# A change to a kernel

A Trainium2 kernel in Tile. Each change is traced through the code before it is run; then its result is given, and at the end why.

## The inputs

From the reference program:

~~~python
kernel_name = 'mk_perceiver_d2_seqx_r2_9e5c8c'
~~~

The reference program's inputs, by name, type and shape:

~~~text
x: float32 [8, 64, 512]
ctx_1024: float32 [8, 1601, 512]
mask_BxS2_bf1: bool [8, 1601]
L0_xattn_Wq: float32 [1024, 512]
L0_xattn_Wkv: float32 [2048, 512]
L0_xattn_Wout: float32 [512, 1024]
L0_xattn_b_out: float32 [512]
L0_attn_q_w: float32 [1024, 512]
L0_attn_k_w: float32 [256, 512]
L0_attn_v_w: float32 [256, 512]
L0_attn_o_w: float32 [512, 1024]
L0_attn_dw_r: float32 [512, 1, 7]
L0_attn_pw_r: float32 [512, 512]
L0_attn_dw_i: float32 [512, 1, 7]
L0_attn_pw_i: float32 [512, 512]
L0_attn_gate_w: float32 [512, 512]
L0_attn_alpha_raw: float32 [1]
L0_ffn_W_proj: float32 [512, 512]
L0_ffn_b_proj: float32 [512]
L0_ffn_W_gate: float32 [512, 8]
L0_ffn_W1: float32 [8, 512, 2048]
L0_ffn_b1: float32 [8, 2048]
L0_ffn_ln1_g: float32 [8, 2048]
L0_ffn_ln1_b: float32 [8, 2048]
L0_ffn_W2: float32 [8, 2048, 512]
L0_ffn_b2: float32 [8, 512]
L0_ffn_ln_g: float32 [512]
L0_ffn_ln_b: float32 [512]
L1_xattn_Wq: float32 [512, 512]
L1_xattn_bq: float32 [512]
L1_xattn_Wk: float32 [512, 512]
L1_xattn_bk: float32 [512]
L1_xattn_Wv: float32 [512, 512]
L1_xattn_bv: float32 [512]
L1_xattn_Wp: float32 [512, 512]
L1_xattn_bp: float32 [512]
L1_xattn_q_gamma: float32 [32]
L1_xattn_q_beta: float32 [32]
L1_xattn_k_gamma: float32 [32]
L1_xattn_k_beta: float32 [32]
L1_attn_Wq: float32 [512, 512]
L1_attn_Wk: float32 [512, 512]
L1_attn_Wv: float32 [512, 512]
L1_attn_u: float32 [16, 32]
L1_attn_v: float32 [16, 32]
L1_attn_Wo: float32 [512, 512]
L1_attn_bo: float32 [512]
L1_ffn_w1: float32 [2048, 512]
L1_ffn_b1: float32 [2048]
L1_ffn_w2: float32 [512, 2048]
L1_ffn_b2: float32 [512]
~~~

## The kernel

This version passes the check below. Parts that the changes do not touch are left out, as marked.

~~~python
from contextlib import ExitStack
import numpy as np
import concourse.bass as bass
import concourse.tile as tile
from concourse import mybir
from concourse.bass import ds, ts
from concourse.masks import make_identity
F32 = mybir.dt.float32
BF16 = mybir.dt.bfloat16
U8 = mybir.dt.uint8
AF = mybir.ActivationFunctionType
ALU = mybir.AluOpType
AX = mybir.AxisListType
PSUM = bass.MemoryType.PSUM
DRAM = bass.MemoryType.DRAM
P = 128
B, S, D = 8, 64, 512
# ... lines 18 to 20 left out
KT = [(k, min(P, NKV - k)) for k in range(0, NKV, P)]
KC = [(k, min(512, NKV - k)) for k in range(0, NKV, 512)]
NG = 8
FMAX = float(np.finfo(np.float32).max)
EPS = 1e-5
MAGIC = 1.5 * 2.0**23
class Ctx:
    def __init__(self, tc, pool):
        self.tc = tc
        self.nc = nc = tc.nc
        self.turn = 0
        self.ident = pool.tile([P, P], F32, tag="ident", name="ident")
        make_identity(nc, self.ident)
        self.nhalf = pool.tile([P, 16], F32, tag="nhalf", name="nhalf")
        nc.gpsimd.memset(self.nhalf, -0.5)
# ... lines 36 to 41 left out
    def rsqrt(self, out, in_, scale, eps, tmp):
        self.nc.vector.tensor_scalar(tmp, in_, scale, eps, ALU.mult, ALU.add)
        self.nc.gpsimd.tensor_tensor(out, tmp, self.nhalf[:, : out.shape[-1]], ALU.pow)
    def layernorm(self, pool, x, out):
# ... lines 46 to 54 left out
        for t in range(NT):
            nc.vector.tensor_scalar(
                out[:, t, :], x[:, t, :], mv[:, t, 0:1], rstd[:, t : t + 1], ALU.subtract, ALU.mult
# ... lines 58 to 65 left out
def bcast_rows(ap, n=P):
    return ap.unsqueeze(0).partition_broadcast(n) if ap.ndim == 1 else ap.partition_broadcast(n)
MASKED = -(2.0**126)
H2 = P // 2
NK = len(KT)
TAIL, LAST = KT[-1][1], NK - 1
HALF = NG // 2 * P
QH = HALF // 2
NPAIR = LAST // 2
# ... lines 75 to 82 left out
def l0_xattn(K, x, d, ternary):
    tc, nc = K.tc, K.nc
    with ExitStack() as es:
        wp = es.enter_context(tc.tile_pool(name="a_w", bufs=1))
        cp = es.enter_context(tc.tile_pool(name="a_ctx", bufs=NPAIR))
        dp = es.enter_context(tc.tile_pool(name="a_d", bufs=1, space=DRAM))
        ps_x = es.enter_context(tc.tile_pool(name="a_ps_x", bufs=2, space=PSUM))
        ps_y = es.enter_context(tc.tile_pool(name="a_ps_y", bufs=2, space=PSUM))
        ps_z = es.enter_context(tc.tile_pool(name="a_ps_z", bufs=2, space=PSUM))
# ... lines 92 to 94 left out
        ones = wp.tile([P, H2], F32, tag="ones", name="ones")
        nc.gpsimd.memset(ones, 1.0)
        ctxT_tail = wp.tile([P, DC, P], F32, tag="ctxT_tail", name="ctxT_tail")
        nc.gpsimd.memset(ctxT_tail, 0.0)
        ctx_tail = wp.tile([P, D], F32, tag="ctx_tail", name="ctx_tail")
        bias = wp.tile([P, B, NK], F32, tag="bias", name="bias")
        qk_all = dp.tile([B, P, DC, NG, 2, S], F32, tag="qk_all", name="qk_all")
# ... lines 102 to 106 left out
        def load_columns(b):
            pairs = []
            for i in range(NPAIR):
                q = cp.tile([P, 7, QH], F32, tag="pair", name="ctxT")
                for j in range(2):
                    nc.sync.dma_start(
                        q[:, ds(2 * j, 2), :].rearrange("p h (c n) -> p (h c) n", n=P),
                        d["ctxT"][b, :, ts(2 * i + j, P)].rearrange("(c p) n -> p c n", p=P),
                    )
                Quarters.left(nc, q)
                pairs.append(q)
            return pairs
        def load_rows(b):
            pairs = []
            for i in range(NPAIR):
                q = cp.tile([P, 7, QH], F32, tag="pair", name="ctx")
                for j in range(2):
                    nc.sync.dma_start(
                        q[:, 0:4, :].rearrange("p (h j) n -> p j h n", j=2)[:, j],
                        d["ctx"][b, ts(2 * i + j, P), :].rearrange("p (h n) -> p h n", n=QH),
                    )
                Quarters.left(nc, q)
                pairs.append(q)
            return pairs
        def load_tails(b):
            nc.sync.dma_start(
                ctxT_tail[:, :, :TAIL], d["ctxT"][b, :, LAST * P :].rearrange("(c p) n -> p c n", p=P)
            )
            nc.sync.dma_start(ctx_tail[:TAIL], d["ctx"][b, LAST * P :, :])
        def right_of(qk):
            t = wp.tile([P, 4, 2, QH], F32, tag="qt", name="qt")
            b11, b12 = qk[:, 0:2, :QH], qk[:, 0:2, QH:]
            b21, b22 = qk[:, 2:4, :QH], qk[:, 2:4, QH:]
            nc.gpsimd.tensor_sub(t[:, 0], b12, b11)
            nc.gpsimd.tensor_sub(t[:, 1], b22, t[:, 0])
            nc.gpsimd.tensor_sub(t[:, 2], b22, b12)
            nc.gpsimd.tensor_sub(t[:, 3], b21, t[:, 1])
            return t
        def queries_of(b, half):
            qk = wp.tile([P, DC, HALF], F32, tag="qk", name="qk")
            nc.sync.dma_start(
                qk.rearrange("p c n -> p c n"),
                qk_all[b, :, :, ts(half, NG // 2)].rearrange("p c g h q -> p c (g h q)"),
            )
            return qk, right_of(qk)
        with tc.tile_pool(name="a_q", bufs=1) as qp, tc.tile_pool(name="a_st", bufs=3) as stp:
            wqT = qp.tile([P, DC, 1024], F32, tag="wqT", name="wqT")
            wk = qp.tile([P, NG, D], F32, tag="wk", name="wk")
            xn = qp.tile([P, NT, D], F32, tag="xn", name="xn")
            xnT = qp.tile([P, DC, B * S], F32, tag="xnT", name="xnT")
            qT = qp.tile([P, NG, B * S], F32, tag="qT", name="qT")
# ... lines 158 to 161 left out
            m8 = qp.tile([B * NK, P], U8, tag="m8", name="m8")
            m32 = qp.tile([B * NK, P], F32, tag="m32", name="m32")
            nc.gpsimd.memset(m8, 0)
            for b in range(B):
                nc.scalar.dma_start(
                    m8[b * NK : b * NK + LAST, :], d["mask"][b, : LAST * P].rearrange("(k p) -> k p", p=P)
                )
                nc.scalar.dma_start(m8[b * NK + LAST : (b + 1) * NK, :TAIL], d["mask"][b : b + 1, LAST * P :])
            load_tails(0)
            ctxT = load_columns(0)
# ... lines 172 to 175 left out
            for g in range(NG):
                ps = bank([P, B * S], "q_ps")
                for c in range(DC):
                    nc.tensor.matmul(ps, lhsT=wqT[:, c, ts(g, P)], rhs=xnT[:, c, :], start=c == 0, stop=c == DC - 1)
                nc.scalar.mul(qT[:, g, :], ps, 64**-0.5)
            qk = wp.tile([P, DC, HALF], F32, tag="qk", name="qk")
            for g in range(0, NG, 2):
                for c in range(DC):
                    stage = stp.tile([P, B, 2, 2, S], F32, tag="stage", name="stage")
                    for i in range(2):
                        pair = [bank([P, B, S], "qk_ps") for _ in range(2)]
                        for h in range(2):
                            nc.tensor.matmul(
                                pair[h].rearrange("p b q -> p (b q)"),
                                lhsT=wk[ds(h * H2, H2), g + i, ts(c, P)],
                                rhs=qT[ds(h * H2, H2), g + i, :],
# ... lines 192 to 194 left out
                        for h in range(2):
                            K.copy(stage[:, :, i, h, :], pair[h])
                    if g < NG // 2:
                        nc.gpsimd.tensor_copy(
                            qk[:, c, ds(g * P, 2 * P)], stage[:, 0].rearrange("p g h q -> p (g h q)")
                        )
                    b0 = 1 if g < NG // 2 else 0
                    nc.sync.dma_start(
                        qk_all[b0:, :, c, g : g + 2].rearrange("b p g h q -> p b (g h q)"),
                        stage[:, b0:].rearrange("p b g h q -> p b (g h q)"),
                    )
            now = qk, right_of(qk)
            nc.vector.tensor_copy(m32, m8)
            ps = ps_m.tile([P, B * NK], F32, tag="mm", name="m_ps")
            nc.tensor.transpose(ps, m32, K.ident[: B * NK, : B * NK])
            nc.vector.tensor_scalar(
                bias.rearrange("p b k -> p (b k)"), ps, 1.0, -MASKED, ALU.subtract, ALU.mult
            )
            for t in range(NT):
                nc.vector.tensor_add(x[:, t, :], x[:, t, :], bo)
# ... lines 215 to 229 stand in the diff
            def add(self, mul, take):
                x_, y_, z_ = (
                    pool.tile([P, HALF], F32, tag=tag, name=f"{tag}_ps")[:, :QH]
                    for pool, tag in ((ps_x, "x"), (ps_y, "y"), (ps_z, "z"))
                )
                p1 = tp.tile([P, QH], F32, tag="p1", name="p1")
                u2 = tp.tile([P, QH], F32, tag="u2", name="u2")
                p5 = tp.tile([P, QH], F32, tag="p5", name="p5")
                mul(x_, 1, True)
                take.p1(p1, x_)
                self.seventh()
                mul(z_, 5, True)
                take.p5(p5, z_)
                mul(y_, 2, True)
                take.c11(y_, p1)
                self.fourth()
                mul(x_, 6, False)
                take.u2(u2, x_)
                mul(z_, 3, False)
                take.c12(z_, u2)
                self.before = mul, take, x_, p5
            def seventh(self):
                if self.before:
                    mul, take, x_, p5 = self.before
                    mul(x_, 7, False)
                    take.c22(x_, p5)
            def fourth(self):
                if self.before:
                    mul, take, x_, _ = self.before
                    mul(x_, 4, False)
                    take.c21(x_)
                self.before = None
            def end(self):
# ... lines 263 to 270 stand in the diff
            p1 = u2 = p5 = keep
            def sum(self, j, n, ps, other):
                nc.vector.scalar_tensor_tensor(
                    self.s[:, self.k + j, ts(n, QH)], ps, self.bias[j], other, ALU.add, ALU.add
                )
            def c11(self, ps, p1):
                self.sum(0, 0, ps, p1)
            def c12(self, ps, u2):
                self.sum(0, 1, ps, u2)
            def c22(self, ps, p5):
# ... lines 281 to 289 stand in the diff
            }
            ps = ps_m.tile([P, HALF], F32, tag="mm", name="s_ps")
            for c in range(DC):
                nc.tensor.matmul(ps, lhsT=ctxT_tail[:, c, :], rhs=qk[:, c, :], start=c == 0, stop=c == DC - 1)
            nc.scalar.activation(s[:, LAST, :], ps, AF.Identity, bias=bias[:, b, LAST : LAST + 1], scale=1.0)
            run = Run()
            for i in range(NPAIR):
                def mul(ps, n, start, i=i):
                    for e in range(2):
                        nc.tensor.matmul(
                            ps,
                            lhsT=ctxT[i][:, Quarters.LEFT[n], ts(e, P)],
                            rhs=right[n][:, e, :],
                            start=start and e == 0,
# ... lines 304 to 324 stand in the diff
            top = tp.tile([P, 4], F32, tag="top", name="top")
            nc.vector.tensor_reduce(top, ps, AX.X, ALU.max)
            ps = ps_m.tile([P, HALF], F32, tag="mm", name="top_ps")
            for i in range(4):
# ... lines 329 to 343 stand in the diff
            def of(self, h, n):
                return self.a[:, 2 * h + self.m, ts(n, QH)]
            def keep(self, out, ps, h, n):
                if self.first:
                    nc.scalar.copy(out, ps)
                else:
                    nc.vector.tensor_add(out, ps, self.of(h, n))
# ... lines 351 to 354 left out
            def p5(self, out, ps):
                if self.first:
                    w = ps_m.tile([P, HALF], F32, tag="mm", name="w_ps")[:, :QH]
# ... lines 358 to 362 left out
            def c11(self, ps, p1):
                if self.first:
                    self.tail(ps, 0, 0, False)
                nc.vector.tensor_add(self.of(0, 0), ps, p1)
            def c12(self, ps, u2):
                if self.first:
                    self.tail(ps, 0, 1, False)
                nc.vector.tensor_add(self.of(0, 1), ps, u2)
            def c22(self, ps, p5):
                nc.vector.tensor_add(self.of(1, 1), ps, p5)
            def c21(self, ps):
                if self.first:
                    self.tail(ps, 1, 0, False)
# ... lines 376 to 395 stand in the diff
                            nc.tensor.matmul(
                                ps,
                                lhsT=ctx[pair][:, Quarters.LEFT[n], ts(m, P)],
                                rhs=right[n][:, i, :],
                                start=start and i == 0,
                                stop=i == 2,
                                skip_group_check=not start,
                            )
                    def tail(ps, h, n, start, m=m):
                        nc.tensor.matmul(
                            ps,
                            lhsT=ctx_tail[:TAIL, ts(2 * h + m, P)],
                            rhs=s[:TAIL, LAST, ts(n, QH)],
                            start=start,
                            stop=True,
                            skip_group_check=not start,
                        )
                    run.add(mul, Mixed(a, m, part == 0, tail))
# ... lines 414 to 426 stand in the diff
            for g in range(NG // 2):
                for c in range(DC):
                    for h in range(2):
                        nc.tensor.matmul(
                            ps[ds(h * H2, H2), g, :],
                            lhsT=wvT[:, c, ds((half * (NG // 2) + g) * P + h * H2, H2)],
                            rhs=a5[:, c, g, h, :],
                            start=c == 0,
                            stop=c == DC - 1,
                        )
            nc.vector.tensor_mul(o[:, ts(half, NG // 2)], ps, rs)
# ... lines 438 to 444 stand in the diff
                    g = h * (NG // 2) + i
                    nc.tensor.matmul(
# ... lines 447 to 475 stand in the diff
PADL = NHIGH + KS - 1
def fourier_constants():
    n = np.arange(S)
    f = np.arange(S // 2 + 1)
    ang = 2 * np.pi * ((f[:, None] * n[None, :]) % S) / S
    fwd = np.stack([np.cos(ang), -np.sin(ang)])
# ... lines 482 to 488 left out
    for b in range(2):
        at = slice(b * NHIGH, (b + 1) * NHIGH)
        for part in range(2):
            conv[b, :, part, b, KS - 1 :] = fwd[part, NLOW:].T
            high[b, :, part, at] = fwd[part, NLOW:].T
            ihigh[part, at, b, :] = inv[part, NLOW:]
            mean[b, :, part, at] = 1.0 / S
    low = np.zeros((B, S, B, 2, NLOW))
    ilow = np.zeros((B, 2, NLOW, B, S))
    for b in range(B):
        for part in range(2):
            low[b, :, b, part] = fwd[part, :NLOW].T
            ilow[b, part, :, b] = inv[part, :NLOW]
    group = np.arange(64) // NLOW
    apart = np.where(group[:, None] == group[None, :], 0.0, -FMAX)
    f32 = {
# ... lines 505 to 509 left out
        "c_ilow": ilow.reshape(64, B * S),
# ... lines 511 to 513 left out
def l0_attn(K, x, d, after_loads):
    tc, nc = K.tc, K.nc
    with ExitStack() as es:
        wp = es.enter_context(tc.tile_pool(name="b_w", bufs=1))
# ... lines 518 to 540 left out
        nc.sync.dma_start(raw, d["L0a_alpha"].unsqueeze(0).partition_broadcast(64))
# ... lines 542 to 545 left out
        ps = pm.tile([P, D], F32, tag="mm", name="xl_ps")
# ... lines 547 to 550 left out
        ps = pm.tile([P, DC, 64], F32, tag="mm", name="xlT_ps")
# ... lines 552 to 557 left out
        qb = bp.tile([P, NG, P], F32, tag="qb", name="qb")
        nc.gpsimd.memset(qb, 0.0)
        ps = pm.tile([P, NG, 64], F32, tag="mm", name="q_ps")
        for g in range(NG):
# ... lines 562 to 565 left out
        for h in range(2):
            r = ds(64 * h, 64)
            nc.scalar.mul(qb[r, :, ds(64 * h, 64)], ps[r], 64**-0.5)
        kT = bp.tile([P, 4, 64], F32, tag="kT", name="kT")
        ps = pm.tile([P, 4, 64], F32, tag="mm", name="k_ps")
# ... lines 571 to 577 left out
        ps = pm.tile([P, 256], F32, tag="mm", name="v_ps")
# ... lines 579 to 595 left out
        s = bp.tile([P, NG, 64], F32, tag="s", name="s")
        ps = pm.tile([P, NG, 64], F32, tag="mm", name="s_ps")
        for g in range(NG):
            nc.tensor.matmul(ps[:, g, :], lhsT=qb[:, g, :], rhs=kT[:, g // 2, :], start=True, stop=True)
        nc.vector.tensor_add(s, ps, apart.unsqueeze(1).to_broadcast([P, NG, 64]))
        rs = softmax_rows(K, rp, s)
        p = pairs_attend(
            K, bp, pm, s, rs, [v[:, ds(64 * (g // 2), 64)] for g in range(NG)], 64, shared=True
        )
        pT = bp.tile([P, 4, P], F32, tag="pT", name="pT")
        ps = pm.tile([P, 4, P], F32, tag="mm", name="pT_ps")
# ... lines 607 to 610 left out
        nc.vector.tensor_scalar(alpha[:, 1:2], alpha[:, 0:1], -1.0, 1.0, ALU.mult, ALU.add)
        fused = bp.tile([64, D], F32, tag="fused", name="fused")
        nc.vector.tensor_scalar_mul(fused, xl, alpha[:, 1:2])
        ps = pm.tile([P, D], F32, tag="mm", name="a_ps")
        for n in range(8):
            nc.tensor.matmul(
                ps[:64],
                lhsT=pT[:, n // 2, ds(64 * (n % 2), 64)],
# ... lines 619 to 622 left out
        nc.vector.scalar_tensor_tensor(fused, ps[:64], alpha[:, 0:1], fused, ALU.mult, ALU.add)
        z = bp.tile([P, DC, NT, 2, 64], F32, tag="z", name="z")
        nc.gpsimd.memset(z, 0.0)
        for c in range(DC):
            for part in range(2):
                y = rp.tile([P, B, NHIGH], F32, tag="y", name="y")
                src = xc[:, c, part].rearrange("p t b l -> p (t b) l")
                for j in range(KS):
                    w = dw[:, c, part, j : j + 1]
                    if j == 0:
                        nc.vector.tensor_scalar_mul(y, src[:, :, ds(j, NHIGH)], w)
                    else:
                        nc.vector.scalar_tensor_tensor(y, src[:, :, ds(j, NHIGH)], w, y, ALU.mult, ALU.add)
                nc.scalar.activation(
                    z[:, c, :, part, : 2 * NHIGH], y.rearrange("p (t b) l -> p t (b l)", b=2), AF.Gelu
# ... lines 638 to 683 left out
        ps = psum.tile([P, 4, P], F32, tag="mm", name="pa_t")
# ... lines 685 to 688 left out
    ps = psum.tile([P, NG, 64], F32, tag="mm", name="pa_ps")
# ... lines 690 to 693 left out
def own_heads(K, o, ps, rs, e, shared=False):
# ... lines 695 to 713 left out
class Experts:
    MORE = 2
    def __init__(self, K, pool, d):
        self.K, self.pool, self.d = K, pool, d
        self.more = None
        self.held = {}
# ... lines 720 to 735 left out
        self.held[e] = w1, w2
def l0_ffn(K, x, d, experts):
    tc, nc = K.tc, K.nc
    with ExitStack() as es:
        wp = es.enter_context(tc.tile_pool(name="c_w", bufs=1))
        bp = es.enter_context(tc.tile_pool(name="c_b", bufs=1))
        lp = es.enter_context(tc.tile_pool(name="c_l", bufs=2))
        experts.more = es.enter_context(tc.tile_pool(name="c_m", bufs=experts.MORE))
        ph = es.enter_context(tc.tile_pool(name="c_psh", bufs=4, space=PSUM))
        pt = es.enter_context(tc.tile_pool(name="c_pst", bufs=2, space=PSUM))
# ... lines 746 to 752 left out
        before = weight("c_before", [P, P], d["c_before"])
        slot = weight("c_slot", [P, P], d["c_slot"])
# ... lines 755 to 760 left out
        ones = wp.tile([P, P], F32, tag="ones", name="ones")
# ... lines 762 to 765 left out
        with tc.tile_pool(name="c_q", bufs=1) as qp:
# ... lines 767 to 787 left out
            top = qp.tile([P, NT], F32, tag="top", name="top")
# ... lines 789 to 836 left out
        class Hidden:
            def __init__(self, e, got):
                self.e, (self.tok, self.b1, self.b2) = e, got
                self.w1, self.w2 = experts.held.pop(e)
                self.h = rp.tile([P, HID], F32, tag="h", name="h")
                self.st = rp.tile([P, 4, 6], F32, tag="st", name="st")
                self.hT = rp.tile([P, 16, CAP], F32, tag="hT", name="hT")
# ... lines 844 to 859 left out
            def turn(self, n):
                ps = pt.tile([P, 4, CAP], F32, tag="t", name="hT_ps")
                for i in range(4):
                    f = 4 * n + i
                    nc.tensor.transpose(ps[:, i, :], self.h[:, ts(f, P)], K.ident)
                    nc.scalar.activation(
                        self.hT[:, f, :], ps[:, i, :], AF.Gelu,
                        bias=be1[:, self.e, f : f + 1], scale=g1[:, self.e, f : f + 1],
# ... lines 868 to 876 left out
        now, after = Hidden(0, gather(0)), gather(1)
# ... lines 878 to 880 left out
        for e in range(E_):
# ... lines 882 to 894 left out
            now = then
# ... lines 896 to 931 left out
def l1_xattn(K, x, d):
    tc, nc = K.tc, K.nc
    NK = len(KT)
    with ExitStack() as es:
        wp = es.enter_context(tc.tile_pool(name="d_w", bufs=1))
        cp = es.enter_context(tc.tile_pool(name="d_c", bufs=5))
        rp = es.enter_context(tc.tile_pool(name="d_r", bufs=3))
        ps_s = es.enter_context(tc.tile_pool(name="d_ps_s", bufs=3, space=PSUM))
# ... lines 940 to 950 left out
            t = cp.tile([P, DC, CK[-1][1]], F32, tag="ctxT", name="ctxT")
# ... lines 952 to 956 left out
        ctxT = [load(0, i) for i in range(4)]
# ... lines 958 to 962 left out
        wo = chunked(wp, "L1x_Wp")
# ... lines 964 to 967 left out
        ones = wp.tile([P, 64], F32, tag="ones", name="ones")
# ... lines 969 to 983 left out
        ps = ps_t.tile([P, DC], F32, tag="t", name="bk_ps")
        nc.tensor.matmul(ps, lhsT=center, rhs=bk, start=True, stop=True)
        nc.vector.tensor_copy(bk, ps)
        def project_keys(ctxT, c, r):
            sums = None
            for i, (k0, n) in enumerate(CK):
# ... lines 990 to 997 left out
                if i % 2 == 0:
                    sums = [sq]
# ... lines 1000 to 1011 left out
                rows = last_sums if g else rp.tile([P, 384], F32, tag="sums", name="sums", bufs=2)
# ... lines 1013 to 1035 left out
        ps = ps_m.tile([P, D], F32, tag="mm", name="bo_ps")
# ... lines 1037 to 1041 left out
        with tc.tile_pool(name="d_q", bufs=1) as qp, tc.tile_pool(name="d_l", bufs=2) as lp:
# ... lines 1043 to 1072 left out
        tp = es.enter_context(tc.tile_pool(name="d_t", bufs=2))
# ... lines 1074 to 1083 left out
        def scores(b, c, r):
            s = sp.tile([P, 2, NK, P], F32, tag="s", name="s")
            for k0 in range(0, NK, 4):
                n = min(4, NK - k0)
                pair = [ps_s.tile([P, 4, P], F32, tag="s", name="s_ps") for _ in range(2)]
                for i in range(n):
                    for j in range(2):
                        rows = ds(64 * j, 64)
                        nc.tensor.matmul(
                            pair[j][:, i, :],
                            lhsT=kT[c][rows, ts(k0 + i, P)],
                            rhs=qb[rows, c, b].rearrange("p h q -> p (h q)"),
                            start=True,
                            stop=True,
                        )
                for j in range(2):
                    out = s[:, j, ds(k0, n), :].rearrange("p k (h q) -> p k h q", h=2)
                    in_ = pair[j][:, :n, :].rearrange("p k (h q) -> p k h q", h=2)
                    by = r[:, ds(k0, n), ds(2 * j, 2)].unsqueeze(3).to_broadcast([P, n, 2, S])
                    if k0 + n < NK:
                        nc.vector.tensor_mul(out, in_, by)
                    else:
                        nc.vector.scalar_tensor_tensor(out, in_, past[:, 0:1], by, ALU.add, ALU.mult)
            return s
        def fold(s, op, out):
            t = tp.tile([P, 2, 6, P], F32, tag="fold", name="fold", bufs=1)
            nc.vector.tensor_tensor(t, s[:, :, 0:6, :], s[:, :, 6:12, :], op)
            nc.vector.tensor_tensor(t[:, :, 0:3, :], t[:, :, 0:3, :], t[:, :, 3:6, :], op)
            nc.vector.tensor_tensor(out, t[:, :, 0, :], t[:, :, 1, :], op)
            nc.vector.tensor_tensor(t[:, :, 3, :], t[:, :, 2, :], s[:, :, 12, :], op)
            nc.vector.tensor_tensor(out, out, t[:, :, 3, :], op)
        def softmax(s):
            m = tp.tile([P, 2, P], F32, tag="m", name="m")
            fold(s, ALU.max, m)
            ps = ps_t.tile([P, 2, P], F32, tag="t", name="m_ps")
            for j in range(2):
                nc.tensor.transpose(ps[:, j, :], m[:, j, :], K.ident)
            top = tp.tile([P, 2], F32, tag="top", name="top")
            nc.vector.tensor_reduce(top, ps, AX.X, ALU.max)
            ps = ps_t.tile([P, 2, P], F32, tag="t", name="top_ps")
            for j in range(2):
                nc.tensor.matmul(
                    ps[:, j, :], lhsT=top[:, j : j + 1].to_broadcast([P, P]), rhs=K.ident, start=True, stop=True
                )
            for j in range(2):
                nc.vector.tensor_sub(s[:, j], s[:, j], ps[:, j, :].unsqueeze(1).to_broadcast([P, NK, P]))
                nc.scalar.activation(s[:, j], s[:, j], AF.Exp)
            total = tp.tile([P, 2, P], F32, tag="total", name="total")
            fold(s, ALU.add, total)
            return total
        def attend(c, s, total, acc, rs):
            for k in range(NK):
                for j in range(2):
                    nc.tensor.matmul(
                        acc[ds(64 * j, 64), c, :],
                        lhsT=v[:, k, ds(c * P + 64 * j, 64)],
                        rhs=s[:, j, k, :],
                        start=k == 0,
                        stop=k == NK - 1,
                    )
            ps = ps_t.tile([P, P], F32, tag="t", name="sum_ps")
            for j in range(2):
                nc.tensor.matmul(ps[ds(64 * j, 64)], lhsT=ones, rhs=total[:, j, :], start=True, stop=True)
            nc.vector.reciprocal(rs[:, c, :], ps)
        def project_out(t, oT):
            ps = ps_m.tile([P, D], F32, tag="mm", name="out_ps")
            for c in range(DC):
                nc.tensor.matmul(
                    ps,
                    lhsT=oT[:, c].rearrange("p b q -> p (b q)"),
                    rhs=wo[:, c, :],
                    start=c == 0,
                    stop=c == DC - 1,
                )
            nc.vector.tensor_add(x[:, t, :], x[:, t, :], ps)
        oT = None
        for b in range(B):
            more = b + 1 < B
# ... lines 1162 to 1165 left out
            s, total = [None] * DC, [None] * DC
# ... lines 1167 to 1200 left out
            if b % 2 == 0:
                oT = tp.tile([P, DC, 2, S], F32, tag="oT", name="oT", bufs=1)
            for i in range(4):
                r, own = ds(DH * i, DH), ds(64 * (i % 2), 64)
                nc.vector.tensor_mul(oT[r, :, b % 2, :], acc[r, :, own], rs[r, :, own])
            ctxT, r_of = after, r_next
        project_out(NT - 1, oT)
# ... lines 1208 to 1213 left out
def l1_attn(K, x, d, while_shifting):
    tc, nc = K.tc, K.nc
    with ExitStack() as es:
        wp = es.enter_context(tc.tile_pool(name="e_w", bufs=1))
# ... lines 1218 to 1220 left out
        qp = tc.tile_pool(name="e_q", bufs=1)
# ... lines 1222 to 1231 left out
        wk, wv, wo = chunked("L1a_Wk"), chunked("L1a_Wv"), chunked("L1a_Wo")
        bo = weight("L1a_bo", [P, D], bcast_rows(d["L1a_bo"]))
        shift = dp.tile([B, 2, DC, 2, S * (S + 1)], F32, tag="shift", name="shift")
        xT = wp.tile([P, DC, B * S], F32, tag="xT", name="xT")
        qu = wp.tile([P, DC, B, 2, S], F32, tag="qu", name="qu")
        qv = q_pool.tile([P, DC, B, 2, S], F32, tag="qv", name="qv")
# ... lines 1238 to 1244 left out
        for c in range(DC):
            ps = pm.tile([P, B * S], F32, tag="mm", name="q_ps")
            for i in range(DC):
                nc.tensor.matmul(ps, lhsT=wq[:, i, ts(c, P)], rhs=xT[:, i, :], start=i == 0, stop=i == DC - 1)
            for i in range(4):
                r = ds(DH * i, DH)
                q = ps[r].rearrange("p (b q) -> p b q", b=B)
                nc.scalar.activation(
                    qv[r, c, :, i % 2, :], q, AF.Identity, bias=uvs[r, 1, c : c + 1], scale=DH**-0.5
                )
                nc.vector.tensor_scalar(
                    qu[r, c, :, i % 2, :], q, uv[r, 0, c : c + 1], DH**-0.5, ALU.add, ALU.mult
                )
        def of_pairs(t, qb, rhs, name):
            halves = [pm.tile([P, DC, 2, S], F32, tag="mm", name=name) for _ in range(2)]
            for c in range(DC):
                for b in range(2):
                    for j in range(2):
                        r = ds(64 * j, 64)
# ... lines 1264 to 1271 left out
        for t in range(NT):
# ... lines 1273 to 1277 left out
            for b in range(2):
                for h in range(2):
                    nc.sync.dma_start(
                        shift[2 * t + b, :, :, h, :].rearrange("j c (q k) -> q (j c) k", k=S + 1),
                        y[ds(64 * h, 64), :, :, b, :].rearrange("q j c k -> q (j c) k"),
# ... lines 1283 to 1286 left out
        kT = bp.tile([P, DC, B * S], F32, tag="kT", name="kT")
        v = bp.tile([P, NT, D], F32, tag="v", name="v")
        shifted = []
        for t in range(NT):
            z = bp.tile([P, 2, 2, DC, S], F32, tag=f"z{t}", name=f"z{t}")
            for b in range(2):
                for h in range(2):
                    nc.sync.dma_start(
                        z[ds(64 * h, 64), b].rearrange("q j c k -> q (j c) k"),
                        shift[2 * t + b, :, :, h, S:].rearrange("j c (q k) -> q (j c) k", k=S),
                    )
            shifted.append(z)
        for c in range(DC):
            ps = pm.tile([P, B * S], F32, tag="mm", name="k_ps")
# ... lines 1301 to 1308 left out
        def probabilities(t):
            z = shifted[t].rearrange("p b j c k -> p j c b k")
            p = rp.tile([P, 2, DC, 2, S], F32, tag="p", name="p")
            halves = of_pairs(t, qu, lambda r, c, b: kT[r, c, ds(b * S, S)], "s_ps")
# ... lines 1313 to 1316 left out
            wide = m.unsqueeze(2).to_broadcast([P, 16, S])
            nc.vector.tensor_reduce(m, rows, AX.X, ALU.max)
            nc.vector.tensor_sub(rows, rows, wide)
            nc.scalar.activation(rows, rows, AF.Exp)
            nc.vector.tensor_reduce(m, rows, AX.X, ALU.add)
# ... lines 1322 to 1332 left out
        def attend(t, pT):
            o = [pm.tile([P, DC, 2, S], F32, tag="mm", name="o_ps") for _ in range(2)]
            for c in range(DC):
                for j in range(2):
                    for b in range(2):
                        r = ds(64 * b, 64)
                        nc.tensor.matmul(
                            o[b][ds(64 * j, 64), c].rearrange("p h q -> p (h q)"),
                            lhsT=v[r, t, ds(c * P + 64 * j, 64)],
                            rhs=pT[r, j, c, :],
                            start=True,
                            stop=True,
                        )
            oT = rp.tile([P, DC, 2, S], F32, tag="oT", name="oT")
            for b in range(2):
                for i in range(4):
                    r = ds(DH * i, DH)
                    (nc.vector.tensor_copy if i % 2 else nc.scalar.copy)(oT[r, :, b, :], o[b][r, :, i % 2, :])
            return oT
        def out(t, oT):
            ps = pm.tile([P, D], F32, tag="mm", name="out_ps")
            for c in range(DC):
                nc.tensor.matmul(
                    ps,
                    lhsT=oT[:, c].rearrange("p b q -> p (b q)"),
                    rhs=wo[:, c, :],
# ... lines 1359 to 1364 left out
        for t in range(NT):
            if t + 1 < NT:
                p[t + 1] = probabilities(t + 1)
            out(t, attend(t, turn(p[t])))
class TernaryWeights:
    PIECES = 16
    def __init__(self, K, pool, memory, d):
# ... lines 1372 to 1377 stand in the diff
        self.w1_out = memory.tile([P, DC, HID], BF16, tag="w1_out", name="w1_out")
        self.w2_out = memory.tile([P, HID // P, D], BF16, tag="w2_out", name="w2_out")
        self.from_ = [d["L1f_w1T"][ts(i // 2, P), ts(i % 2, 1024)] for i in range(8)]
        self.from_ += [d["L1f_w2T"][ts(i, 256), :].rearrange("(c p) n -> p c n", p=P) for i in range(8)]
        self.to = [self.w1_out[:, i // 2, ts(i % 2, 1024)] for i in range(8)]
        self.to += [self.w2_out[:, ts(i, 2), :] for i in range(8)]
    def pass_by(self, pool, i):
        w = pool.tile([P, 1024], F32, tag="wraw", name="wraw")
# ... lines 1386 to 1389 left out
    def measure(self, pool, i):
        w = self.pass_by(pool, i)
        self.nc.scalar.activation(w, w, AF.Abs, accum_out=self.part[:, i // 8, i % 8 : i % 8 + 1])
    def scales(self, ps, ones):
        nc = self.nc
        nc.tensor.matmul(
            ps, lhsT=ones.to_broadcast([P, P]), rhs=self.part.rearrange("p n c -> p (n c)"), start=True, stop=True
        )
        nc.vector.tensor_reduce(self.size, ps.rearrange("p (n c) -> p n c", c=8), AX.X, ALU.add)
        nc.vector.tensor_scalar(self.size, self.size, 1.0 / (HID * D), 1e-5, ALU.mult, ALU.max)
        nc.vector.reciprocal(self.scale, self.size)
    def round(self, pool, i):
# ... lines 1402 to 1410 stand in the diff
        self.w1 = pool.tile([P, DC, HID], BF16, tag="w1q", name="w1q")
        self.w2 = pool.tile([P, HID // P, D], BF16, tag="w2q", name="w2q")
        for c in range(4):
            nc.sync.dma_start(self.w1[:, c, :], self.w1_out[:, c, :])
        for c in range(4):
            nc.sync.dma_start(self.w2[:, ts(c, 4), :], self.w2_out[:, ts(c, 4), :])
def rms_levels(K, pool, y, scratch, out):
# ... lines 1418 to 1422 left out
    scale = pool.tile([P, 1], F32, tag="rl_scale", name="rl_scale")
# ... lines 1424 to 1427 left out
    nc.vector.tensor_scalar(am, am, rms, 1e-5, ALU.mult, ALU.max)
    nc.vector.reciprocal(scale, am)
    nc.vector.tensor_scalar_mul(scale, scale, 127.0)
    nc.vector.tensor_scalar_mul(level, am, 1.0 / 127.0)
    nc.vector.tensor_scalar(y, y, rms, scale, ALU.mult, ALU.mult)
    nc.vector.tensor_scalar(out, y, MAGIC, MAGIC, ALU.add, ALU.subtract)
    return level
def l1_ffn(K, x, d, w):
    tc, nc = K.tc, K.nc
    with ExitStack() as es:
        wp = es.enter_context(tc.tile_pool(name="f_w", bufs=1))
        rp = es.enter_context(tc.tile_pool(name="f_r", bufs=2))
        ph = es.enter_context(tc.tile_pool(name="f_psh", bufs=4, space=PSUM))
        pt = es.enter_context(tc.tile_pool(name="f_pst", bufs=2, space=PSUM))
# ... lines 1442 to 1448 left out
        def first(t):
# ... lines 1450 to 1454 left out
            ps = pt.tile([P, 4, P], BF16, tag="t", name="xT_ps")
# ... lines 1456 to 1459 left out
            for n in range(4):
# ... lines 1461 to 1465 left out
                nc.vector.scalar_tensor_tensor(
                    h[:, ts(n, 512)], ps, level, b1[:, ts(n, 512)], ALU.mult, ALU.add
# ... lines 1468 to 1473 left out
        def second(t, hq, level):
            hT = rp.tile([P, 16, P], BF16, tag="hT", name="hT")
            for n in range(4):
                ps = pt.tile([P, 4, P], BF16, tag="t", name="hT_ps")
# ... lines 1478 to 1484 left out
            nc.vector.scalar_tensor_tensor(o, ps, level, b2, ALU.mult, ALU.add)
            nc.vector.tensor_add(o, o, x[:, t, :])
            nc.sync.dma_start(d["out"][ts(t, P), :], o)
        before = None
        for t in range(NT):
            got = first(t)
            if before is not None:
                second(t - 1, *before)
            before = got
        second(NT - 1, *before)
def program(tc, d):
    nc = tc.nc
    with tc.tile_pool(name="const", bufs=1) as cp, tc.tile_pool(name="memory", bufs=1, space=DRAM) as memory:
        K = Ctx(tc, cp)
        x = cp.tile([P, NT, D], F32, tag="x", name="x")
        nc.sync.dma_start(x, d["x"].rearrange("(t p) d -> p t d", p=P))
        w = TernaryWeights(K, cp, memory, d)
        l0_xattn(K, x, d, w)
        with tc.tile_pool(name="experts", bufs=4) as ep:
# ... lines 1504 to 1507 left out
        with tc.tile_pool(name="ternary", bufs=1) as tp:
            l1_attn(K, x, d, lambda: w.load(tp))
            l1_ffn(K, x, d, w)
def pair_rows(w, groups, e):
    n = NG // groups
    return w.reshape(groups, n, 2, e, D).transpose(0, 2, 1, 3, 4).reshape(groups, 2, n * e, D)
def layout(i):
# ... lines 1515 to 1520 left out
    return {
        "x": i["x"].reshape(B * S, D),
        "ctx": i["ctx_1024"],
        "ctxT": i["ctx_1024"].transpose(0, 2, 1),
# ... lines 1525 to 1528 left out
        "L0x_Wo": i["L0_xattn_Wout"].T,
# ... lines 1530 to 1558 left out
        "c_center": (np.eye(P) - np.kron(np.eye(P // DH), np.ones((DH, DH))) / DH).astype(np.float32),
# ... lines 1560 to 1592 left out
~~~

## The check

Each version is built for the chip and then run in the instruction-level simulator with its race detector on. The run must end, and the outputs must be finite and agree with the reference within bounds. A version can fail by a data race, a semaphore race, a deadlock, NaN or inf, wrong values, a read of memory that it has not written, or a refusal by the build. The simulator fills memory that was never written with NaN and refuses most reads of bytes that still belong to an earlier tile. Tile gives a tile its slot at its first write; tiles of one tag take their slots in the order in which the code first writes them, while other ready work may be reordered; a deadlock over slots is found when the kernel is built.

## Change 1, to the kernel above

~~~diff
--- before.py
+++ after.py
@@ -215,15 +215,15 @@
         sp = es.enter_context(tc.tile_pool(name="a_s", bufs=2))
         tp = es.enter_context(tc.tile_pool(name="a_t", bufs=2))
         zp = es.enter_context(tc.tile_pool(name="a_z", bufs=1))
-        def aside(b):
-            if b in (1, 2):
-                for i in range(8):
-                    ternary.measure(zp, 8 * (b - 1) + i)
-            if b == 3:
+        def aside(step):
+            if 1 <= step < 7:
+                for i in range(3 * (step - 1), min(3 * step, 16)):
+                    ternary.measure(zp, i)
+            if step == 7:
                 ternary.scales(ps_m.tile([P, 16], F32, tag="mm", name="w_ps"), ones[:, 0:1])
-            if 3 <= b < 7:
-                for i in range(4):
-                    ternary.round(zp, 4 * (b - 3) + i)
+            if 7 <= step < 15:
+                for i in range(2):
+                    ternary.round(zp, 2 * (step - 7) + i)
         class Run:
             def __init__(self):
                 self.before = None
@@ -263,8 +263,8 @@
                 self.seventh()
                 self.fourth()
         class Scores:
-            def __init__(self, s, b, i):
-                self.s, self.k = s, 2 * i
+            def __init__(self, s, m, b, i):
+                self.s, self.m, self.k = s, m, 2 * i
                 self.bias = [bias[:, b, 2 * i + j : 2 * i + j + 1] for j in range(2)]
             def keep(self, out, ps):
                 nc.scalar.copy(out, ps)
@@ -281,9 +281,12 @@
                 self.sum(1, 1, ps, p5)
             def c21(self, ps):
                 nc.scalar.activation(self.s[:, self.k + 1, :QH], ps, AF.Identity, bias=self.bias[1], scale=1.0)
+                for k in (self.k, self.k + 1):
+                    nc.vector.tensor_max(self.m, self.m if k else self.s[:, LAST, :], self.s[:, k, :])
         def scores(b, qkt, ctxT):
             qk, qt = qkt
             s = sp.tile([P, NK, HALF], F32, tag="s", name="s")
+            m = tp.tile([P, HALF], F32, tag="m", name="m")
             right = {
                 1: qk[:, 0:2, :QH], 2: qk[:, 2:4, :QH], 3: qk[:, 2:4, QH:],
                 4: qt[:, 3], 5: qt[:, 0], 6: qt[:, 1], 7: qt[:, 2],
@@ -304,21 +307,10 @@
                             stop=e == 1,
                             skip_group_check=not start,
                         )
-                run.add(mul, Scores(s, b, i))
+                run.add(mul, Scores(s, m, b, i))
             run.end()
-            return s
-        def fold(s, q, op, out):
-            t = tp.tile([P, NPAIR, QH], F32, tag="fold", name="fold", bufs=1)
-            nc.vector.tensor_tensor(t, s[:, 0:6, q], s[:, 6:12, q], op)
-            nc.vector.tensor_tensor(t[:, 0:3, :], t[:, 0:3, :], t[:, 3:6, :], op)
-            nc.vector.tensor_tensor(out, t[:, 0, :], t[:, 1, :], op)
-            nc.vector.tensor_tensor(out, out, t[:, 2, :], op)
-        def softmax(s):
-            m = tp.tile([P, HALF], F32, tag="m", name="m")
-            for i in range(2):
-                q = ts(i, QH)
-                fold(s, q, ALU.max, m[:, q])
-                nc.vector.tensor_max(m[:, q], m[:, q], s[:, LAST, q])
+            return s, m
+        def top_of(m):
             ps = ps_m.tile([P, 4, P], F32, tag="mm", name="m_ps")
             for i in range(4):
                 nc.tensor.transpose(ps[:, i, :], m[:, ts(i, P)], K.ident)
@@ -329,15 +321,28 @@
                 nc.tensor.matmul(
                     ps[:, ts(i, P)], lhsT=top[:, i : i + 1].to_broadcast([P, P]), rhs=K.ident, start=True, stop=True
                 )
+            return ps
+        def softmax(s, top):
+            parts = []
+            for k in (LAST, *range(0, LAST, 2)):
+                n = min(2, NK - k)
+                nc.vector.tensor_sub(s[:, k : k + n], s[:, k : k + n], top.unsqueeze(1).to_broadcast([P, n, HALF]))
+                nc.scalar.activation(s[:, k : k + n], s[:, k : k + n], AF.Exp)
+                if k in (4, 10):
+                    by = s[:, k - 4 : k + 2, :].rearrange("p (i j) q -> p j i q", j=2)
+                    b11, b12 = by[:, 0, :, :QH], by[:, 0, :, QH:]
+                    b21, b22 = by[:, 1, :, :QH], by[:, 1, :, QH:]
+                    t = tp.tile([P, 4, 3, QH], F32, tag="pt", name="pt")
+                    nc.vector.tensor_sub(t[:, 0], b12, b11)
+                    nc.vector.tensor_sub(t[:, 1], b22, t[:, 0])
+                    nc.vector.tensor_sub(t[:, 2], b22, b12)
+                    nc.vector.tensor_sub(t[:, 3], b21, t[:, 1])
+                    parts.append({1: b11, 2: b21, 3: b22, 4: t[:, 3], 5: t[:, 0], 6: t[:, 1], 7: t[:, 2]})
             total = tp.tile([P, HALF], F32, tag="total", name="total")
-            for i in range(4):
-                q = ts(i, P)
-                nc.vector.tensor_sub(s[:, :, q], s[:, :, q], ps[:, q].unsqueeze(1).to_broadcast([P, NK, P]))
-                nc.scalar.activation(s[:, :, q], s[:, :, q], AF.Exp)
-            for i in range(2):
-                q = ts(i, QH)
-                fold(s, q, ALU.add, total[:, q])
-            return total
+            for k in range(1, LAST):
+                nc.vector.tensor_add(total, total if k > 1 else s[:, 0, :], s[:, k, :])
+            nc.vector.tensor_add(total[:TAIL], total[:TAIL], s[:TAIL, LAST, :])
+            return parts, total
         class Mixed:
             def __init__(self, a, m, first, tail):
                 self.a, self.m, self.first, self.tail = a, m, first, tail
@@ -376,20 +381,12 @@
                     nc.scalar.copy(self.of(1, 0), ps)
                 else:
                     nc.vector.tensor_add(self.of(1, 0), ps, self.of(1, 0))
-        def attend(half, s, total, ctx, o):
+        def attend(half, s, soft, ctx, o):
             a = tp.tile([P, DC, HALF], F32, tag="a", name="a", bufs=1)
+            parts, total = soft
             run = Run()
-            for part in range(2):
+            for part, right in enumerate(parts):
                 pairs = range(3 * part, 3 * part + 3)
-                by = s[:, 6 * part : 6 * part + 6, :].rearrange("p (i j) q -> p j i q", j=2)
-                b11, b12 = by[:, 0, :, :QH], by[:, 0, :, QH:]
-                b21, b22 = by[:, 1, :, :QH], by[:, 1, :, QH:]
-                t = tp.tile([P, 3, 3, QH], F32, tag="pt", name="pt")
-                nc.vector.tensor_sub(t[:, 0], b12, b11)
-                nc.vector.tensor_sub(t[:, 1], b22, t[:, 0])
-                nc.vector.tensor_sub(b12, b22, b12)
-                nc.vector.tensor_sub(t[:, 2], b21, t[:, 1])
-                right = {1: b11, 2: b21, 3: b22, 4: t[:, 2], 5: t[:, 0], 6: t[:, 1], 7: b12}
                 for m in range(2):
                     def mul(ps, n, start, m=m, pairs=pairs, right=right):
                         for i, pair in enumerate(pairs):
@@ -414,13 +411,9 @@
             run.end()
             a5 = a.rearrange("p c (g h q) -> p c g h q", h=2, q=S)
             total4 = total.rearrange("p (g h q) -> p g h q", h=2, q=S)
-            tail4 = s[:TAIL, LAST, :].rearrange("p (g h q) -> p g h q", h=2, q=S)
             sums = ps_m.tile([P, NG // 2, S], F32, tag="mm", name="sum_ps")
             for h in range(2):
-                nc.tensor.matmul(sums[ds(h * H2, H2)], lhsT=ones, rhs=total4[:, :, h, :], start=True, stop=False)
-                nc.tensor.matmul(
-                    sums[ds(h * H2, H2)], lhsT=ones[:TAIL], rhs=tail4[:, :, h, :], start=False, stop=True
-                )
+                nc.tensor.matmul(sums[ds(h * H2, H2)], lhsT=ones, rhs=total4[:, :, h, :], start=True, stop=True)
             rs = tp.tile([P, NG // 2, S], F32, tag="rs", name="rs")
             nc.vector.reciprocal(rs, sums)
             ps = ps_m.tile([P, NG // 2, S], F32, tag="mm", name="v_ps")
@@ -438,7 +431,7 @@
         def project_out(t, o):
             ps = ps_m.tile([P, D], F32, tag="mm", name="o_ps")
             for h in range(2):
-                w = tp.tile([P, 3, 3, QH], F32, tag="pt", name="wo").rearrange("p i j q -> p (i j q)")
+                w = tp.tile([P, 4, 3, QH], F32, tag="pt", name="wo").rearrange("p i j q -> p (i j q)")
                 w = w[:, : NG // 2 * D].rearrange("p (g n) -> p g n", n=D)
                 nc.sync.dma_start(w, d["L0x_Wo"][ts(h, NG // 2 * P), :].rearrange("(g p) n -> p g n", p=P))
                 for i in range(NG // 2):
@@ -447,29 +440,31 @@
                         ps, lhsT=o[:, g].rearrange("p b q -> p (b q)"), rhs=w[:, i, :], start=g == 0, stop=g == NG - 1
                     )
             nc.vector.tensor_add(x[:, t, :], x[:, t, :], ps)
-        o = None
-        first = scores(0, now, ctxT)
-        totals = [softmax(first), None]
-        for b in range(B):
-            more = b + 1 < B
-            if b % 2 == 0:
-                o = tp.tile([P, NG, 2, S], F32, tag="o", name="o", bufs=1)
-            second = scores(b, queries_of(b, 1), load_columns(b))
-            attend(0, first, totals[0], load_rows(b), o[:, :, b % 2, :])
-            totals[1] = softmax(second)
-            aside(b)
-            ctx = None
-            if more:
-                nc.sync.dma_start(
-                    ctxT_tail[:, :, :TAIL], d["ctxT"][b + 1, :, LAST * P :].rearrange("(c p) n -> p c n", p=P)
-                )
-                first = scores(b + 1, queries_of(b + 1, 0), load_columns(b + 1))
-            attend(1, second, totals[1], load_rows(b), o[:, :, b % 2, :])
-            if more:
-                nc.sync.dma_start(ctx_tail[:TAIL], d["ctx"][b + 1, LAST * P :, :])
-                totals[0] = softmax(first)
-            if b % 2:
-                project_out(b // 2, o)
+        o = tp.tile([P, NG, 2, S], F32, tag="o", name="o", bufs=1)
+        before = None
+        for step in range(2 * B + 1):
+            if step < 2 * B:
+                b, half = divmod(step, 2)
+                if step:
+                    now, ctxT = queries_of(b, half), load_columns(b)
+                    if half == 0:
+                        nc.sync.dma_start(
+                            ctxT_tail[:, :, :TAIL], d["ctxT"][b, :, LAST * P :].rearrange("(c p) n -> p c n", p=P)
+                        )
+                s, m = scores(b, now, ctxT)
+                top = top_of(m)
+            if before:
+                b0, half0 = divmod(step - 1, 2)
+                attend(half0, *before, load_rows(b0), o[:, :, b0 % 2, :])
+                if half0 and b0 + 1 < B:
+                    nc.sync.dma_start(ctx_tail[:TAIL], d["ctx"][b0 + 1, LAST * P :, :])
+            if step < 2 * B:
+                before = s, softmax(s, top)
+            aside(step)
+            if step and step % 4 == 0:
+                project_out(step // 4 - 1, o)
+                if step < 2 * B:
+                    o = tp.tile([P, NG, 2, S], F32, tag="o", name="o", bufs=1)
 NLOW = 4
 NHIGH = 29
 KS = 7
@@ -1372,6 +1367,8 @@
         nc = self.nc = K.nc
         self.ident = pool.tile([P, P], BF16, tag="identq", name="identq")
         nc.vector.tensor_copy(self.ident, K.ident)
+        self.down = pool.tile([P, 1], F32, tag="wdown", name="wdown")
+        nc.gpsimd.memset(self.down, -MAGIC)
         self.part = pool.tile([P, 2, 8], F32, tag="wpart", name="wpart")
         self.size = pool.tile([P, 2], F32, tag="wsize", name="wsize")
         self.scale = pool.tile([P, 2], F32, tag="wscale", name="wscale")
@@ -1402,9 +1399,9 @@
         nc, n = self.nc, i // 8
         w = self.pass_by(pool, i)
         q = pool.tile([P, 1024], BF16, tag="wq", name="wq")
-        nc.vector.tensor_scalar(w, w, self.scale[:, n : n + 1], 1.0, ALU.mult, ALU.min)
-        nc.vector.tensor_scalar(w, w, -1.0, MAGIC, ALU.max, ALU.add)
-        nc.vector.tensor_scalar_sub(q, w, MAGIC)
+        nc.vector.tensor_scalar(w, w, self.scale[:, n : n + 1], MAGIC, ALU.mult, ALU.add)
+        nc.scalar.activation(q, w, AF.Identity, bias=self.down, scale=1.0)
+        nc.vector.tensor_scalar(q, q, 1.0, -1.0, ALU.min, ALU.max)
         nc.sync.dma_start(self.to[i], self.shaped(q, i))
     def load(self, pool):
         nc = self.nc
~~~

### Trace

1. The hunks, in order.
 - `aside(step)`: spreads measure, scales and round over steps 1 to 14. Touches pool `a_z`, one `ps_m` tile of tag "mm", `part`.
 - `Scores`: takes `m`; `c21` adds two `tensor_max` into `m`, reading s rows k, k+1 and LAST.
 - `scores`: allocates `m` [P,512] (tag "m", 2 slots), returns `s, m`.
 - `fold` and old `softmax` go; `top_of(m)` returns a PSUM tile of tag "mm".
 - New `softmax(s, top)`: subtract, exp, two "pt" tiles [P,4,3,QH], lists `parts`, `total`.
 - `attend`: takes `parts, total`; its own "pt" tiles and in-place `b12` go; the tail matmul of the sums goes.
 - `project_out`: "wo" tile, tag "pt", shape now [P,4,3,QH].
 - Main loop: 17 steps, software pipelined; `o` (tag "o", bufs=1) renewed after `project_out`.
 - `TernaryWeights`: new `wdown` [P,1]; `round` changes its arithmetic.

2. Constants. The old fold read `s[:, 6:12]` as NPAIR=6 blocks, so LAST=12 and NK=13. HALF=512, QH=256. Pools: `a_t` has bufs=2, `a_s` 2, `a_ctx` 6. The bufs of `ps_m` are on a left-out line; `ps_x`, `ps_y` and `ps_z` take 6 of 8 banks, so `ps_m` has at most 2.

3. `aside`. Step 1 measures 0..2, step 4 measures 9..11, step 6 measures `range(15, 16)`, so all 16 entries of `part` are written. Step 7 runs `scales`, then rounds 0 and 1; step 14 rounds 14 and 15. The counts match PIECES=16 and the order is intact.

4. Is `m` formed before all of s is there? For pair 0 the calls are `take.c11`, `take.c12` in its own `add`; `take.c22` (`seventh`) and then `take.c21` (`fourth`) in the next `add`. Thus c21 is the last quarter written, and the maxima follow it. For k=0 the first operand is `self.s[:, LAST, :]`, written by the tail activation before the run starts; for k=1..11 it is `self.m`. The last pair is closed by `run.end()`, with `seventh` and `fourth`. All 13 rows enter.

5. New `softmax` values. Loop order is 12, 0, 2, 4, 6, 8, 10, with n=1 at 12. At k=4 `by` is rows 0..5, at k=10 rows 6..11, all exponentiated by then. t[0]=b12-b11, t[1]=b22-t[0], t[2]=b22-b12, t[3]=b21-t[1], mapped to 5, 6, 7, 4 as before, with b12 no longer overwritten. `total` gets its first write from s[0]+s[1], then rows 2..11, then the TAIL rows of row 12. That replaces the removed `ones[:TAIL]` matmul, and the sums group is now one matmul with start and stop. `top` is one PSUM operand beside an SBUF operand, and the output is SBUF: legal on VectorE.

6. Space. "pt" grows from 9216 to 12288 bytes, times 2 slots: +6144. The removed "fold" was 6*256*4 = 6144, one slot. Net 0 in `a_t`. `wdown` is one padded [P,1] tile. This growth is small.

7. `round`. MAGIC is added in fp32, which rounds to an integer; ScalarE Identity with bias -MAGIC yields that integer in bf16, and the clamp to ±1 follows. Large integers rounded in bf16 still clamp. `self.down` is memset in the constructor. Rounding then clamping equals clamping then rounding here.

8. Does holding `top` over `attend` block "mm"? With two slots, `top_ps` holds one while attend wants several. The seven `tensor_sub` that read `top` depend only on `s` and `top`, not on attend or on a "pt" slot, so the scheduler can place them while attend's tiles wait. `top_ps` can then be released under either slot policy. No cycle from this pair alone.

9. Tails. `ctxT_tail` is refilled when half==0 and before `scores`; `ctx_tail` after `attend` of half 1, before the next batch's. Step 0 uses `load_tails(0)`. Both in order.

10. Lifetime of "pt". The slots are 2. Steps 0 to 3: `softmax(step)` writes A(step) and B(step), read by `attend` in step+1. At step 1 the attend reads A0, B0, then softmax(1) writes A1, B1 into slots that this attend frees. This works while nothing else takes the tag.

11. Step 4. Order in the code: scores(4), top_of, attend with A3, B3, `before = s, softmax(s, top)` writing A4, B4, `aside(4)`, then `project_out(0, o)`. The last makes `w = tp.tile([P, 4, 3, QH], F32, tag="pt", name="wo")` and writes it by `nc.sync.dma_start(w, ...)`. Both slots now belong to A4 and B4. Their last readers are the matmuls `rhs=right[n][:, i, :]` of `attend` in step 5. In the old code the "pt" tiles were born and consumed inside one attend, so none was live when `project_out` ran.

12. Is this wait harmless, as attend(5) could run ahead of `project_out(0)`? Attend(5) needs its ctx pairs, its accumulator `a` (freed by attend in step 4), x/y/z PSUM tiles, and the new `o` only at its final `tensor_mul`, after all readers of A4 and B4. So `o` with bufs=1 does not close a cycle: the multiply can wait for `project_out(0)`.

13. The tag "mm" is different. `project_out(0)` makes `ps = ps_m.tile([P, D], F32, tag="mm", name="o_ps")`, whose first write is the matmul with `rhs=w[:, i, :]`, so it needs "wo" loaded. Later "mm" tiles in code order are `s_ps`, `m_ps`, `top_ps` of step 5 and then, in attend(5), `w = ps_m.tile([P, HALF], F32, tag="mm", name="w_ps")` inside `Mixed.p5` with `self.first` true for part 0. Tiles of one tag are first written in code order, so `w_ps` cannot be written before `o_ps`.

14. Can part 0 of attend(5) finish with `w_ps` blocked? In `add`, `take.p5(p5, z_)` precedes `mul(z_, 3, False)`, which accumulates into the z_ that p5 must take first. Lines 358 to 362 of p5 are left out, but it creates `w` for the first part and has `z_` as its source. Even if `mul(z_, 3, False)` were independent of `w`, `seventh` needs p5's result for `c22`, and the x_ bank is reused after two runs. A4 is freed only when both m=0 and m=1 of part 0 have finished with numbers 4 to 7, number 4 of m=1 included, and that comes after m=0's results are taken. B4 is read later still.

15. The cycle: "wo" waits for the slot of A4 or B4; that waits for attend(5)'s matmuls; these wait for p5 with `w_ps`; `w_ps` waits its turn behind `o_ps`; `o_ps` waits for the matmul reading "wo". Every edge is fixed by a slot count, a data dependence or tag order, so reordering ready work does not help.

16. Other trips: step 8 and step 12 have the same shape. Step 16 does not, since `step < 2 * B` is false and no new A, B exist. The first occurrence is step 4.

17. Weighing: arithmetic, tails, maxima, sums, rounding and the small space change close. The fault is the "pt" tag, now shared between parts held over a step and the output weights, and it holds on every schedule. Slot allocation is expected to find the cycle at build time: a deadlock. The softest link is the left-out body of p5 in step 14.

Verdict before the run: it deadlocks (chance of passing: 9 in 100).

### Result

The version deadlocked.

~~~text
DeadlockException: Deadlock detected!
Tile wraw_4424 (needed by I-4425, InstDMACopy from kernel.py::1383) is waiting for a slot of tag 'wraw' (without tag= or offset=, a tile's tag is its name) of pool 'a_z' (bufs=1); all of that tag's slots are held by wraw_4417.
Tile qk_3387 (needed by I-3388, InstDMACopy from kernel.py::147) is waiting for a slot of tag 'qk' (without tag= or offset=, a tile's tag is its name) of pool 'a_w' (bufs=1); all of that tag's slots are held by qk_2868.
Tile wo_2854 (needed by I-2855, InstDMACopy from kernel.py::436) is waiting for a slot of tag 'pt' of pool 'a_t' (bufs=2); all of that tag's slots are held by pt_2815, pt_2826.
Tile ctxT_3394 (needed by I-3395, InstDMACopy from kernel.py::112) is waiting for a slot of tag 'pair' of pool 'a_ctx' (bufs=6); all of that tag's slots are held by ctx_3111, ctx_3118, ctx_3125, ctx_3132, ctx_3139, ctx_3146.
Tile x_ps_3225 (needed by I-3231, InstMatmult from kernel.py::393) is waiting for a slot of tag 'x' of pool 'a_ps_x' (bufs=2); all of that tag's slots are held by x_ps_3154, x_ps_3185.
Tile z_ps_3227 (needed by I-3239, InstMatmult from kernel.py::393) is waiting for a slot of tag 'z' of pool 'a_ps_z' (bufs=2); all of that tag's slots are held by z_ps_3156, z_ps_3187.
If the tiles on a line above must be live at the same time, raise bufs= for their tag or give some of them another tag.
  line 1586, in kernel: with tile.TileContext(nc) as tc:
~~~

## Trying a fix

Step 15 found this cycle: `wo_2854` waits for tag `pt`, whose two slots `pt_2815` and `pt_2826` are A4 and B4. The other lines follow from it. The output weights need a slot not held over a step; the 8192-byte slot of `a` fits exactly and adds no space.

~~~diff
--- before.py
+++ after.py
@@ -432,6 +432,5 @@
             ps = ps_m.tile([P, D], F32, tag="mm", name="o_ps")
             for h in range(2):
-                w = tp.tile([P, 4, 3, QH], F32, tag="pt", name="wo").rearrange("p i j q -> p (i j q)")
-                w = w[:, : NG // 2 * D].rearrange("p (g n) -> p g n", n=D)
+                w = tp.tile([P, NG // 2, D], F32, tag="a", name="wo", bufs=1)
                 nc.sync.dma_start(w, d["L0x_Wo"][ts(h, NG // 2 * P), :].rearrange("(g p) n -> p g n", p=P))
                 for i in range(NG // 2):
~~~

At step 4 the slot of `a` is released by the value matmuls of the attend before `project_out(0)`. The first `wo` then loads, its four matmuls release it to the second, and `o_ps` completes before the next `a` is needed. With one slot the two halves load in turn, without a cycle. Tile sizes are equal, so the space total stays. The remaining risk is a later fault hidden by the deadlock, such as one in `round`, whose values appear sound. Chance of passing: 86 in 100.

The patched version passed the check.

The pass confirms that `wo` leaving tag `pt` ends the deadlock and that `round` and the other hunks hold together here; no hunk was tested alone, and the patched version was not run on a chip. It cures the fault. It gives up the second slot for `wo`, and the next attend cannot write `a` before the last `wo` is read. A tag of its own is another place, at 8192 bytes a slot, untried.

## Why change 1 failed

Two facts decide the case. A tag has a fixed number of slots, which the message gives as `bufs=2` for `pt`, and by the statement of the check tiles of one tag are first written in code order. A third tile therefore waits for the last reader of one of the two held tiles, and no reordering of ready work helps if that reader waits for the third tile. Before the change, each tile named "pt" was made and used up inside one `attend`, so none was live at `project_out`.

On a chip. The build stops while the instructions are being ordered, so no program exists and nothing reaches a chip.

The trace in hindsight. The forecast was right, and by the real cause. Steps 11, 13 and 15 decided it, and they hold. Recounted: 2 × (12288 − 9216) = 6144 bytes, equal to the removed `fold` of 6 × 256 × 4, and seven subtractions that read `top`.

Step 14 rested partly on the left-out body of `p5`, and step 2 on the left-out bufs of `ps_m`. The result shows that attend does stall: `x_ps_3225` waits while two earlier x tiles are held. That fits number 4 of m=1, issued in the third `add`, never being reached. The "mm" edge remains inferred, since no line of the message names that tag. The patched version breaks the cycle at "pt", so its pass does not test that edge alone.

To carry over. When a software-pipelining change makes tiles live across a step, list every other user of their tag that is first written between their creation and their last read. Then check whether the work that would free them waits for that user, by data, by a slot or, as here, by the order of first writes in a second tag.
